# A change to a kernel

A Trainium2 kernel in raw Bass. Each change is traced through the code before it is run; then its result is given, and at the end why.

## The inputs

From the reference program:

~~~python
kernel_name = 'mk_conv_preact_d2_conv_nchw512_r4_cc65c7'
~~~

The reference program's inputs, by name, type and shape:

~~~text
x: float32 [32, 128, 16, 16]
L0_conv_grid1: float32 [128, 12]
L0_conv_base_w1: float32 [16, 128]
L0_conv_spline_w1: float32 [16, 128, 8]
L0_conv_scaler1: float32 [16, 128]
L0_conv_grid2: float32 [16, 12]
L0_conv_base_w2: float32 [128, 16]
L0_conv_spline_w2: float32 [128, 16, 8]
L0_conv_scaler2: float32 [128, 16]
L1_conv_w_pw1: float32 [256, 128]
L1_conv_w_pw2: float32 [128, 256]
L1_conv_star_scale: float32 [1]
L1_conv_star_bias: float32 [1]
L1_conv_rw_fc1_w: float32 [64, 128, 1, 1]
L1_conv_rw_fc1_b: float32 [64]
L1_conv_rw_conv_w: float32 [64, 64, 1, 1]
L1_conv_rw_conv_b: float32 [64]
L1_conv_rw_fc2_w: float32 [1024, 64, 1, 1]
L1_conv_rw_fc2_b: float32 [1024]
L1_conv_sp_fc1_w: float32 [64, 128, 3, 3]
L1_conv_sp_fc1_b: float32 [64]
L1_conv_sp_fc2_w: float32 [1024, 64, 3, 3]
L1_conv_sp_fc2_b: float32 [1024]
L1_conv_complex_weights: float32 [16, 9, 4, 2]
L1_conv_spatial_weights: float32 [16, 16, 4]
~~~

## The kernel

This version passes the check below. Parts that the changes do not touch are left out, as marked.

~~~python
from contextlib import ExitStack
import numpy as np
import concourse.bass as bass
from concourse import mybir
F32 = mybir.dt.float32
F16 = mybir.dt.float16
BF16 = mybir.dt.bfloat16
I32 = mybir.dt.int32
ALU = mybir.AluOpType
ACT = mybir.ActivationFunctionType
AX = mybir.AxisListType.X
P = 128
NB = 32
C = 128
SIDE = 16
HW = SIDE * SIDE
MED = 2 * C
NF = 4
HID = 64
TAPS = 9
PAD = SIDE + 2
KH = 16
KNOTS = 12
ORDER = 3
NK = KNOTS - 1 - ORDER
GROUP = 4
EPS = 1e-5
FMAX = 3.4028235e38
IT = 4
NIT = NB // IT
PAIRS = 5
GROUPS = 6
LEFT_PART = [0, 0, 0, 1, 1, 2]
RIGHT_PART = [0, 1, 2, 0, 1, 0]
X_CHUNKS = 8
HALF = NB // 2
def pair_tap(p):
    return min(2 * p, TAPS - 2)
def slots():
    inner = range(1, SIDE // 2)
    half = SIDE // 2
    found = [((0, 0), (0, half)), ((half, 0), (half, half))]
    for first in (0, 1):
        for ky in range(first, SIDE, 2):
            found += [((ky, kx), (ky, kx)) for kx in inner]
        for ky in range(first, half, 2):
            if ky:
                found += [((ky, kx), (ky, kx)) for kx in (0, half)]
    assert len(found) == P
    return found
# ... lines 51 to 78 left out
class Steps:
    def __init__(self, eng, sem):
        self.eng, self.sem, self.base, self.n = eng, sem, 0, 0
    def did(self, ins):
        ins.then_inc(self.sem, 1)
        self.n += 1
    def settle(self):
        self.eng.wait_ge(self.sem, self.base + self.n)
    def then(self, ins):
        self.did(ins)
        self.settle()
    def enter(self, start, i, per):
        self.base, self.n = start + i * per, 0
    def leave(self, start, rounds, per):
        assert self.n == per, self.n
        self.base, self.n = start + rounds * per, 0
EARLY = {"ident": P, "group": P, "grid1": KNOTS, "spline1": NK * KH, "base1": KH, "scaler1": KH}
KAN2 = {"grid2": KNOTS, "spline2": NK * C, "base2": C, "scaler2": C}
LATER = {"conv": TAPS * HID, "rw1": HID, "pw1": MED, "rwc": P, "pw2": MED, "logit_bias": 16, "hidden_bias": 3,
         "star": 2, "forward": 4 * 64, "inverse": 2 * P, "pixel_filters": 2 * NF}
SYM = {"sym": 4 * 2 * P, "filters": 2 * 2 * NF}
def columns(pack, name):
    lo = sum(list(pack.values())[:list(pack).index(name)])
    return slice(lo, lo + pack[name])
def build(nc, x, early, kan2, later, sym, branch_r, branch_s, out):
    ctx = ExitStack()
    with ctx:
        def sb(name, shape, dt=F32):
            return ctx.enter_context(nc.sbuf_tensor(name, shape, dt))
        def ps(name, shape, dt=F32):
            return ctx.enter_context(nc.psum_tensor(name, shape, dt))
        def sem(name):
            return ctx.enter_context(nc.semaphore(name))
        x_all = sb("x_all", [P, NB, HW])
# ... lines 113 to 117 left out
        def of(tensor, pack, name):
            return tensor[:, columns(pack, name)]
# ... lines 120 to 146 left out
        ident_b = sb("ident_b", [P, P], BF16)
        coef = sb("coef", [P, 4, NB])
        eps = sb("eps", [P, 1])
        filters = sb("filters", [P, 512], BF16)
# ... lines 151 to 167 left out
        k_rhs = sb("k_rhs", [P, NK + 1, NB])
        zpads = sb("zpads", [P, 2, 2, IT, PAD, PAD], F16)
        zpad = [zpads[:, u] for u in range(2)]
        z32 = sb("z32", [P, IT, HW])
        r1 = sb("r1", [P, 512])
        s1 = sb("s1", [P, 2, SIDE, SIDE])
        r2 = sb("r2", [P, 2, HW], BF16)
        r2_pair = sb("r2_pair", [P, 2])
        r2_sum = sb("r2_sum", [P, NIT, 2])
        rows = sb("rows", [P, 3, 2, SIDE])
        win = sb("win", [P, 3, 3, NIT, 2])
        win_p = sb("win_p", [P, PAIRS, NB])
        r2_p = sb("r2_p", [HID, NB])
# ... lines 181 to 199 left out
        mixed_pixel = bank[3].rearrange("p (m s) -> p m s", m=2)
        in_x = [sem(f"in_x{n}") for n in range(X_CHUNKS)]
        in_early, in_kan2, in_later, in_sym, in_branch = (sem(n) for n in (
            "in_early", "in_kan2", "in_later", "in_sym", "in_branch"))
        zeroed, const_set, kan_w_ready, inv_ready = (sem(n) for n in ("zeroed", "const_set", "kan_w_ready", "inv_ready"))
        dve_step, pool_step = sem("dve_step"), sem("pool_step")
        max_cols, max_rows, max_diag, max_done, max_ready = (sem(n) for n in (
            "max_cols", "max_rows", "max_diag", "max_done", "max_ready"))
        scaled, split_hi, split_lo = sem("scaled"), sem("split_hi"), sem("split_lo")
        filt_done, filt_copied, filt_cols, filt_ready = (sem(n) for n in ("filt_done", "filt_copied", "filt_cols", "filt_ready"))
        dist_ready, rel_ready, gm_in, gm_out, var_ready, std_ready, kan_in, kan_sig, kan_rhs, kan_done, coef_ready = (
            [sem(f"{name}{half}") for half in range(2)] for name in (
                "dist_ready", "rel_ready", "gm_in", "gm_out", "var_ready", "std_ready", "kan_in", "kan_sig",
                "kan_rhs", "kan_done", "coef_ready"))
        tables_set = sem("tables_set")
        zh_ready, zl_ready, z_kept = sem("zh_ready"), sem("zl_ready"), sem("z_kept")
        rw1_done, conv_done, rwc_done = sem("rw1_done"), sem("conv_done"), sem("rwc_done")
        r1_ready, s1_ready, r2_ready = sem("r1_ready"), sem("s1_ready"), sem("r2_ready")
        r2_kept, win_ready = sem("r2_kept"), sem("win_ready")
        sums_ready, logits_done, copied, turned, soft_in, soft_exp = (sem(n) for n in (
            "sums_ready", "logits_done", "copied", "turned", "soft_in", "soft_exp"))
        rt_ready, rt_dup, rt_done, rt_out = sem("rt_ready"), sem("rt_dup"), sem("rt_done"), sem("rt_out")
        v_done, relu_ready, sq_ready, xp_ready, eo_ready = (sem(n) for n in (
            "v_done", "relu_ready", "sq_ready", "xp_ready", "eo_ready"))
        dft_done, xt_done, w_done, spec_ready, sw_ready = (sem(n) for n in (
            "dft_done", "xt_done", "w_done", "spec_ready", "sw_ready"))
        terms_ready, prod_ready, qt_ready, y_done, y_ready = (sem(n) for n in (
            "terms_ready", "prod_ready", "qt_ready", "y_done", "y_ready"))
        sp_done, sp_added, folded_done, folded_ready, waves_ready, fin_ready, stored = (sem(n) for n in (
            "sp_done", "sp_added", "folded_done", "folded_ready", "waves_ready", "fin_ready", "stored"))
        def one(ap, n):
            if isinstance(n, int):
                return ap[:, n]
            return ap[:, bass.ds(n, 1)].squeeze(1)
        def half_of(half):
            return slice(half * HALF, (half + 1) * HALF)
        kan_bank = [bank[6], bank[7]]
        gm_var, gm_mean, kan_hid, kan_out = ([b[:, n * HALF:(n + 1) * HALF] for b in kan_bank] for n in (0, 2, 4, 6))
        block = ctx.enter_context(nc.Block())
        @block.sync
        def _(sp):
            k = NB // X_CHUNKS
            def load(n):
                sp.dma_start(x_all[:, n * k:(n + 1) * k, :],
                             x[n * k:(n + 1) * k].rearrange("b c h w -> c b (h w)")).then_inc(in_x[n], 16)
            sp.dma_start(early_sb[:, :], early).then_inc(in_early, 16)
# ... lines 246 to 252 left out
            out_v = out.rearrange("b c h w -> c b (h w)")
            with sp.Fori(0, NB) as i:
                sp.wait_ge(fin_ready, i + 1)
                sp.dma_start(one(out_v, i), one(x_all, i)).then_inc(stored, 16)
            sp.wait_ge(stored, 16 * NB)
        @block.gpsimd
        def _(pool):
# ... lines 260 to 266 left out
            pool.tensor_tensor(kan2_t[:, 0:NK, :], kan2_t[:, 0:NK, :],
                               scaler2_sb.unsqueeze(1).broadcast_to([KH, NK, C]), ALU.mult).then_inc(kan_w_ready, 1)
            pool.wait_ge(filt_copied, 1)
            pool.wait_ge(in_later, 16)
# ... lines 271 to 276 left out
            for g in range(GROUPS):
                for branch in range(2):
                    sides = slice(2 * branch, 2 * branch + 2)
                    col = g * 8 + (1 - branch) * NF
                    pool.tensor_copy(f_cols[:, sides, col:col + NF], f_part[:, RIGHT_PART[g], sides, :]).then_inc(filt_cols, 1)
            def places(half, layer):
                n = (C, KH)[layer]
                images = half_of(half)
                pool.wait_ge(inv_ready, 2)
                pool.wait_ge(dist_ready[half], layer + 1)
                for k in range(1, ORDER + 1):
                    m = KNOTS - k
                    pool.tensor_tensor(k_rel[0:n, k - 1, 0:m, images], k_dist[0:n, 0:m, images],
                                       k_inv[0:n, layer, k - 1, 0:m].unsqueeze(2).broadcast_to([n, m, HALF]), ALU.mult).then_inc(rel_ready[half], 1)
            places(0, 0)
            pool.wait_ge(split_hi, 1)
            pool.tensor_tensor(split_l[:, :], split_src, split_h[:, :], ALU.subtract).then_inc(split_lo, 1)
            places(0, 1)
            places(1, 0)
            places(1, 1)
            pool.memset(rt_cols[:, :, :, :], 0.0).then_inc(zeroed, 1)
            def products(i):
                pool.wait_ge(terms_ready, 3 * i + 3)
                if not isinstance(i, int) or i >= 1:
                    pool.wait_ge(y_done, i)
                halved = [t[:, :, :, :].rearrange("p m a (o s) -> p m a o s", o=2) for t in (t_re, t_im)]
                pool.tensor_tensor(prod[:, :, :, 0, :], halved[0][:, :, 0], halved[1][:, :, 1], ALU.subtract).then_inc(prod_ready, 1)
                pool.tensor_tensor(prod[:, :, :, 1, :], halved[0][:, :, 1], halved[1][:, :, 0], ALU.add).then_inc(prod_ready, 1)
            def unfold(i):
                pool.wait_ge(folded_ready, i + 1)
                if not isinstance(i, int) or i >= 1:
                    pool.wait_ge(fin_ready, i)
                pool.tensor_tensor(waves[:, 0, :], folded[:, 0, :], folded[:, 1, :], ALU.add).then_inc(waves_ready, 1)
                pool.tensor_tensor(waves[:, 1, :], folded[:, 0, :], folded[:, 1, :], ALU.subtract).then_inc(waves_ready, 1)
                pool.wait_ge(waves_ready, 2 * i + 2)
                pool.wait_ge(sp_added, i + 1)
                pool.tensor_tensor(one(x_all, i), one(x_all, i), waves[:, :, :].rearrange("p u s -> p (u s)"), ALU.add).then_inc(fin_ready, 1)
            products(0)
            products(1)
            unfold(0)
            with pool.Fori(2, NB) as i:
                products(i)
                unfold(i - 1)
            unfold(NB - 1)
        @block.scalar
        def _(act):
# ... lines 323 to 328 left out
            act.activation(f_res[:, 0:2, :], bank[5][:, 0:2 * NF].rearrange("p (a f) -> p a f", a=2), ACT.Identity).then_inc(filt_copied, 1)
            def deviation(half, n):
                act.wait_ge(const_set, 1)
                act.wait_ge(var_ready[half], n)
                act.activation(small[:, 0, half_of(half)], gm_var[half], ACT.Sqrt, bias=eps[:, 0:1]).then_inc(std_ready[half], 1)
            def sigmoid_sum(half, layer):
                n, sums = ((KH, kan_hid), (C, kan_out))[layer]
                act.wait_ge(kan_done[half], layer + 1)
                act.activation(k_in[0:n, 1, half_of(half)], sums[half][0:n, :], ACT.Sigmoid).then_inc(kan_sig[half], 1)
            def sigmoid_in(half, layer):
                n = (C, KH)[layer]
                act.wait_ge(kan_in[half], layer + 1)
                act.activation(k_in[0:n, 1, half_of(half)], k_in[0:n, 0, half_of(half)], ACT.Sigmoid).then_inc(kan_sig[half], 1)
            deviation(0, 1)
            sigmoid_in(0, 0)
            act.wait_ge(max_ready, 1)
            for n, span in enumerate(spans):
                act.activation(later_sb[:, span], later_sb[:, span], ACT.Identity, scale=w_inv[:, n:n + 1]).then_inc(scaled, 1)
            act.wait_ge(scaled, 3)
            act.activation(split_h[:, :], split_src, ACT.Identity).then_inc(split_hi, 1)
            sigmoid_sum(0, 0)
            sigmoid_in(0, 1)
            act.wait_ge(filt_done, 2)
            act.activation(filters[:, :], bank[4].bitcast(BF16)[:, 0:512], ACT.Identity).then_inc(filt_ready, 1)
            sigmoid_sum(0, 1)
            deviation(0, 2)
            def z_high(it, u):
                if not isinstance(it, int) or it >= 2:
                    act.wait_ge(conv_done, it - 1)
                    act.wait_ge(rw1_done, it - 1)
                    act.wait_ge(z_kept, 2 * it - 2)
                for k in range(IT):
                    b = it * IT + k
                    act.activation(zpad[u][:, 0, k, 1:SIDE + 1, 1:SIDE + 1],
                                   one(x_all, b).rearrange("p (h w) -> p h w", w=SIDE), ACT.Identity,
                                   bias=one(coef[:, 3, :].unsqueeze(2), b),
                                   scale=one(coef[:, 2, :].unsqueeze(2), b)).then_inc(zh_ready, 1)
            def hidden(it, u):
                act.wait_ge(rw1_done, it + 1)
                if not isinstance(it, int) or it >= 1:
                    act.wait_ge(rwc_done, it)
                act.activation(r1[:, :], bank[2 + u], ACT.Relu, bias=bias_col[:, 1:2], scale=w_max[:, 1:2]).then_inc(r1_ready, 1)
                act.wait_ge(conv_done, it + 1)
                if not isinstance(it, int) or it >= 1:
                    act.wait_ge(win_ready, it)
                    act.wait_ge(r2_kept, it)
                act.activation(s1[:, :, :, :].rearrange("p j h w -> p (j h w)"), bank[u], ACT.Relu,
                               bias=bias_col[:, 0:1], scale=w_max[:, 0:1]).then_inc(s1_ready, 1)
                act.wait_ge(rwc_done, it + 1)
                if not isinstance(it, int) or it >= 1:
                    act.wait_ge(r2_ready, 2 * it)
                for j in range(2):
                    act.activation(r2[:, j, :], bank[5 + u][:, j * HW:(j + 1) * HW], ACT.Relu,
                                   bias=bias_col[:, 2:3], accum_out=r2_pair[:, j:j + 1]).then_inc(r2_ready, 1)
            act.wait_ge(zeroed, 2)
            act.wait_ge(coef_ready[0], 1)
            z_high(0, 0)
            z_high(1, 1)
            deviation(1, 1)
            sigmoid_in(1, 0)
            hidden(0, 0)
            sigmoid_sum(1, 0)
            sigmoid_in(1, 1)
            z_high(2, 0)
            sigmoid_sum(1, 1)
            deviation(1, 2)
            act.wait_ge(coef_ready[1], 1)
            with act.Fori(1, 3) as j:
                hidden(2 * j - 1, 1)
                z_high(2 * j + 1, 1)
                hidden(2 * j, 0)
                z_high(2 * j + 2, 0)
            def logits_copy(half):
                act.wait_ge(logits_done, half + 1)
                if half:
                    act.wait_ge(turned, 1)
                act.activation(by_image[:, :, :].rearrange("p s m -> p (s m)"), bank[7 - half], ACT.Identity).then_inc(copied, 1)
            def exponentials(half):
                act.wait_ge(soft_in, half + 1)
                act.activation(logit, logit, ACT.Exp).then_inc(soft_exp, 1)
            def repeated_parts(half):
                for g in range(GROUPS):
                    part = LEFT_PART[g]
                    if g != LEFT_PART.index(part):
                        act.wait_ge(rt_ready, 3 * half + part + 1)
                        act.activation(rt_cols[:, half * HALF:(half + 1) * HALF, :, g * 8:g * 8 + 8].rearrange("p b m c -> p c m b"),
                                       rt_part[part][:, :, :].rearrange("p (c m) b -> p c m b", m=2), ACT.Identity).then_inc(rt_dup, 1)
            def relu_square(i):
                act.wait_ge(v_done, i + 1)
                if not isinstance(i, int) or i >= 1:
                    act.wait_ge(sq_ready, i)
                act.activation(relu_v[:, :], bank[0], ACT.Relu, scale=w_max[:, 2:3]).then_inc(relu_ready, 1)
                act.wait_ge(relu_ready, i + 1)
                if not isinstance(i, int) or i >= 1:
                    act.wait_ge(xp_ready, i)
                act.activation(sq_v[:, :], relu_v[:, :], ACT.Square).then_inc(sq_ready, 1)
            def spectrum(i):
                act.wait_ge(dft_done, i + 1)
                if not isinstance(i, int) or i >= 1:
                    act.wait_ge(terms_ready, 3 * i)
                act.activation(spec[:, :, :, :].rearrange("p m a s -> p (m a s)"), bank[2], ACT.Identity).then_inc(spec_ready, 1)
            def spatial_mix(i):
                act.wait_ge(w_done, i + 1)
                if not isinstance(i, int) or i >= 1:
                    act.wait_ge(qt_ready, i)
                act.activation(swt[:, :, :], mixed_pixel, ACT.Identity).then_inc(sw_ready, 1)
            def route_copy(i):
                act.wait_ge(rt_done, i + 1)
                if not isinstance(i, int) or i >= 1:
                    act.wait_ge(w_done, i)
                act.activation(route[:, :, :], bank[7][:, 0:2 * P].rearrange("p (m c) -> p m c", m=2), ACT.Identity).then_inc(rt_out, 1)
            def y_copy(i):
                act.wait_ge(y_done, i + 1)
                if not isinstance(i, int) or i >= 1:
                    act.wait_ge(folded_done, i)
                act.activation(y_sb[:, :, :].rearrange("p a d -> p (a d)"), bank[1][:, 0:2 * C], ACT.Identity).then_inc(y_ready, 1)
            def folded_copy(i):
                act.wait_ge(folded_done, i + 1)
                if not isinstance(i, int) or i >= 1:
                    act.wait_ge(waves_ready, 2 * i)
                act.activation(folded[:, :, :].rearrange("p u s -> p (u s)"), bank[7][:, 2 * P:], ACT.Identity).then_inc(folded_ready, 1)
            hidden(5, 1)
            logits_copy(0)
            z_high(7, 1)
            hidden(6, 0)
            exponentials(0)
# ... lines 455 to 470 left out
            def round_of(i):
                relu_square(i + 2)
                spectrum(i + 1)
                spatial_mix(i + 1)
                route_copy(i + 2)
                y_copy(i)
                folded_copy(i)
            repeated_parts(1)
            with act.Fori(1, NB - 2) as i:
                round_of(i)
            spectrum(NB - 1)
# ... lines 482 to 487 left out
        def _(dve):
# ... lines 489 to 493 left out
            tt(kan1_t[:, 0:NK, :], kan1_t[:, 0:NK, :],
               scaler1_sb.unsqueeze(1).broadcast_to([C, NK, KH]), ALU.mult).then_inc(kan_w_ready, 1)
            dve.tensor_copy(ident_b[:, :], ident).then_inc(const_set, 1)
            def inverses(layer, n, grid):
                for k in range(1, ORDER + 1):
                    steps.did(tt(k_den[0:n, layer, k - 1, 0:KNOTS - k], grid[:, k:KNOTS], grid[:, 0:KNOTS - k], ALU.subtract))
                steps.settle()
                for k in range(1, ORDER + 1):
                    last = dve.reciprocal(k_inv[0:n, layer, k - 1, 0:KNOTS - k], k_den[0:n, layer, k - 1, 0:KNOTS - k])
                    if k < ORDER:
                        steps.did(last)
                last.then_inc(inv_ready, 1)
# ... lines 506 to 508 left out
            def statistics(n):
                dve.wait_ge(in_x[n], 16)
                for b in range(n * NB // X_CHUNKS, (n + 1) * NB // X_CHUNKS):
                    steps.did(dve.bn_stats(stats[:, b, :], x_all[:, b, :]))
            t0, t1, t2, t3, t4, t5 = (small[:, n, :] for n in range(1, 7))
            def channel_stats(half):
                images = half_of(half)
                m_e, m_o, v_e, v_o = (stats[:, images, n] for n in (1, 4, 2, 5))
                steps.settle()
                steps.did(tt(t0[:, images], m_e, m_o, ALU.add))
                steps.did(tt(t1[:, images], m_e, m_o, ALU.subtract))
                steps.did(tt(t2[:, images], v_e, v_o, ALU.add))
                steps.settle()
                dve.tensor_scalar(mean[:, images], t0[:, images], 0.5, None, ALU.mult).then_inc(gm_in[half], 1)
                steps.then(dve.scalar_tensor_tensor(out=t3[:, images], in0=t1[:, images], scalar=0.25, in1=t1[:, images],
                                                    op0=ALU.mult, op1=ALU.mult))
                steps.did(dve.scalar_tensor_tensor(out=var[:, images], in0=t2[:, images], scalar=1.0 / HW, in1=t3[:, images],
                                                   op0=ALU.mult, op1=ALU.add))
                dve.wait_ge(gm_in[half], 1)
            def group_spread(half, n):
                images = half_of(half)
                dve.wait_ge(gm_out[half], n)
                steps.did(dve.tensor_copy(g_mean[:, images], gm_mean[half]))
                steps.then(tt(t0[:, images], mean[:, images], gm_mean[half], ALU.subtract))
                steps.then(tt(t4[:, images], t0[:, images], t0[:, images], ALU.mult))
                tt(t5[:, images], t4[:, images], var[:, images], ALU.add).then_inc(gm_in[half], 1)
            def inverse_deviation(half, n):
                images = half_of(half)
                dve.wait_ge(std_ready[half], n)
                steps.then(dve.reciprocal(small[:, 7, images], small[:, 0, images]))
            def kan_input(half):
                images = half_of(half)
                inverse_deviation(half, 1)
                steps.then(tt(t1[:, images], t0[:, images], small[:, 7, images], ALU.mult))
                steps.did(tt(nan_mask[:, images], t1[:, images], t1[:, images], ALU.is_equal))
                steps.then(dve.memset(t2[:, images], 0.0))
                steps.then(dve.copy_predicated(t2[:, images], nan_mask[:, images], t1[:, images]))
                dve.tensor_scalar(k_in[:, 0, images], t2[:, images], FMAX, -FMAX, ALU.min, ALU.max).then_inc(kan_in[half], 1)
                dve.wait_ge(kan_in[half], 1)
            def kan_layer(half, layer):
                n, grid = ((C, grid1_sb), (KH, grid2_sb))[layer]
                images = half_of(half)
                s = k_in[0:n, 0, images].unsqueeze(1)
                full = [n, KNOTS, HALF]
                tt(k_dist[0:n, :, images], s.broadcast_to(full), grid.unsqueeze(2).broadcast_to(full), ALU.subtract).then_inc(dist_ready[half], 1)
                dve.wait_ge(dist_ready[half], layer + 1)
                steps.then(dve.tensor_scalar(k_ge[0:n, :, images], k_dist[0:n, :, images], 0.0, None, ALU.is_ge))
                steps.then(dve.scalar_tensor_tensor(out=k_bas[0:n, :, images], in0=k_dist[0:n, 1:KNOTS, images], scalar=0.0,
                                                    in1=k_ge[0:n, 0:KNOTS - 1, images], op0=ALU.is_lt, op1=ALU.mult))
                for k in range(1, ORDER + 1):
                    m = KNOTS - k
                    dve.wait_ge(rel_ready[half], ORDER * layer + k)
                    steps.then(tt(k_t[0:n, 0:m, images], k_rel[0:n, k - 1, 0:m, images], k_bas[0:n, 0:m, images], ALU.mult))
                    steps.then(tt(k_u[0:n, 0:m - 1, images], k_t[0:n, 0:m - 1, images], k_t[0:n, 1:m, images], ALU.subtract))
                    if k < ORDER:
                        steps.then(tt(k_bas[0:n, 0:m - 1, images], k_u[0:n, 0:m - 1, images], k_bas[0:n, 1:m, images], ALU.add))
                    else:
                        tt(k_rhs[0:n, 0:NK, images], k_u[0:n, 0:NK, images], k_bas[0:n, 1:m, images], ALU.add).then_inc(kan_rhs[half], 1)
                dve.wait_ge(kan_sig[half], 1 + 2 * layer)
                tt(k_rhs[0:n, NK, images], k_in[0:n, 0, images], k_in[0:n, 1, images], ALU.mult).then_inc(kan_rhs[half], 1)
            def kan_hidden(half):
                images = half_of(half)
                dve.wait_ge(kan_sig[half], 2)
                tt(k_in[0:KH, 0, images], kan_hid[half][0:KH, :], k_in[0:KH, 1, images], ALU.mult).then_inc(kan_in[half], 1)
                dve.wait_ge(kan_in[half], 2)
            def image_coefficients(half):
                ca, cb = (coef[:, n, half_of(half)] for n in range(2))
                images = half_of(half)
                dve.wait_ge(kan_sig[half], 4)
                steps.then(tt(t1[:, images], k_in[:, 1, images], small[:, 7, images], ALU.mult))
                steps.did(dve.tensor_scalar(ca, t1[:, images], 1.0, None, ALU.add))
                steps.then(dve.scalar_tensor_tensor(out=cb, in0=g_mean[:, images], scalar=-1.0, in1=t1[:, images], op0=ALU.mult, op1=ALU.mult))
                steps.did(tt(t2[:, images], ca, mean[:, images], ALU.mult))
                steps.then(tt(t3[:, images], ca, ca, ALU.mult))
                steps.did(tt(var[:, images], t3[:, images], var[:, images], ALU.mult))
                tt(mean[:, images], t2[:, images], cb, ALU.add).then_inc(gm_in[half], 1)
                dve.wait_ge(gm_in[half], 3)
                steps.settle()
            def z_coefficients(half):
                images = half_of(half)
                ca, cb, cza, czb = (coef[:, n, images] for n in range(4))
                inverse_deviation(half, 2)
                steps.did(tt(cza, ca, small[:, 7, images], ALU.mult))
                steps.then(tt(t1[:, images], cb, g_mean[:, images], ALU.subtract))
                tt(czb, t1[:, images], small[:, 7, images], ALU.mult).then_inc(coef_ready[half], 1)
                dve.wait_ge(coef_ready[half], 1)
            for n in range(X_CHUNKS // 2):
# ... lines 596 to 598 left out
            dve.wait_ge(in_later, 16)
            for n, span in enumerate(spans):
                dve.tensor_reduce(maxima[:, n:n + 1], later_sb[:, span], AX, ALU.max, apply_absolute_value=True).then_inc(max_cols, 1)
            kan_input(0)
# ... lines 603 to 605 left out
            dve.tensor_scalar(maxima_d[:, :], ident[0:3, 0:3], maxima_t[:, 0:1], None, ALU.mult).then_inc(max_diag, 1)
            statistics(4)
            dve.wait_ge(max_done, 1)
            steps.then(dve.tensor_scalar(w_max[:, :], bank[0][:, 256:259], 1e-30, None, ALU.max))
            dve.reciprocal(w_inv[:, :], w_max[:, :]).then_inc(max_ready, 1)
            kan_hidden(0)
            kan_layer(0, 1)
            statistics(5)
            image_coefficients(0)
            statistics(6)
            group_spread(0, 2)
            statistics(7)
            channel_stats(1)
            z_coefficients(0)
            group_spread(1, 1)
            ca, cb, cza, czb = (coef[:, n, :] for n in range(4))
            def z_low(it, u):
                base = it * IT
                for k in range(IT):
                    steps.did(dve.tensor_scalar(z32[:, k, :], one(x_all, base + k), one(cza.unsqueeze(2), base + k),
                                                one(czb.unsqueeze(2), base + k), ALU.mult, ALU.add))
                steps.settle()
                dve.wait_ge(zh_ready, base + IT)
                inner = zpad[u][:, :, :, 1:SIDE + 1, 1:SIDE + 1]
                z4 = z32[:, :, :].rearrange("p k (h w) -> p k h w", w=SIDE)
                tt(inner[:, 1], z4, inner[:, 0], ALU.subtract).then_inc(zl_ready, 1)
                for k in range(IT):
                    steps.did(dve.tensor_scalar(one(x_all, base + k), one(x_all, base + k), one(ca.unsqueeze(2), base + k),
                                                one(cb.unsqueeze(2), base + k), ALU.mult, ALU.add))
                steps.settle()
                dve.wait_ge(zl_ready, it + 1)
                kept = z_all[:, bass.ds(base, IT), :, :] if not isinstance(base, int) else z_all[:, base:base + IT, :, :]
                for part in range(2):
                    dve.tensor_copy(kept[:, :, part, :].rearrange("p k (h w) -> p k h w", w=SIDE),
                                    inner[:, part]).then_inc(z_kept, 1)
            def windows(it):
                dve.wait_ge(s1_ready, it + 1)
                flat = s1[:, :, :, :].rearrange("p j h w -> p (j h) w")
                mid = rows[:, 1, :, :].rearrange("p j h -> p (j h)")
                steps.then(dve.tensor_reduce(mid, flat, AX, ALU.add))
                steps.did(tt(rows[:, 0, :, :], rows[:, 1, :, :], s1[:, :, :, SIDE - 1], ALU.subtract))
                steps.then(tt(rows[:, 2, :, :], rows[:, 1, :, :], s1[:, :, :, 0], ALU.subtract))
                def at(ky):
                    w = win[:, ky]
                    return w[:, :, it, :] if isinstance(it, int) else w[:, :, bass.ds(it, 1), :].squeeze(2)
                steps.then(dve.tensor_reduce(at(1), rows[:, :, :, :], AX, ALU.add))
                steps.did(tt(at(0), at(1), rows[:, :, :, SIDE - 1], ALU.subtract))
                tt(at(2), at(1), rows[:, :, :, 0], ALU.subtract).then_inc(win_ready, 1)
                dve.wait_ge(win_ready, it + 1)
                steps.settle()
                dve.wait_ge(r2_ready, 2 * it + 2)
                dve.tensor_copy(one(r2_sum, it), r2_pair[:, :]).then_inc(r2_kept, 1)
            z_low(0, 0)
            z_low(1, 1)
            kan_input(1)
            kan_layer(1, 0)
            windows(0)
            kan_hidden(1)
            kan_layer(1, 1)
            z_low(2, 0)
            image_coefficients(1)
            group_spread(1, 2)
            z_coefficients(1)
            start = steps.base + steps.n
            per = 2 * (2 * IT + 5)
            with dve.Fori(1, 3) as j:
                steps.enter(start - per, j, per)
                windows(2 * j - 1)
                z_low(2 * j + 1, 1)
                windows(2 * j)
                z_low(2 * j + 2, 0)
            steps.leave(start, 2, per)
            def image_sums(half):
                dve.wait_ge(zeroed, 4)
                if half:
                    dve.wait_ge(logits_done, 1)
                its = slice(half * NIT // 2, (half + 1) * NIT // 2)
                dve.wait_ge(r2_kept, its.stop)
                win_b = win_p[:, :, :].rearrange("p q (n g j) -> p q n g j", g=2, j=2)[:, :, its]
                taps = win[:, :, :, :, :].rearrange("p a b n j -> p (a b) n j")[:, :, its]
                r2_b = r2_p[:, :].rearrange("p (n g j) -> p n g j", g=2, j=2)[:, its]
                for g in range(2):
                    rows_g = slice(HID * g, HID * g + HID)
                    for u in range(2):
                        rows_u = slice(HID * u, HID * u + HID)
                        dve.tensor_scalar(win_b[rows_u, 0:4, :, g, :], taps[rows_g, u:8:2], 1.0 / HW, None, ALU.mult).then_inc(sums_ready, 1)
                    dve.tensor_scalar(win_b[HID:P, 4, :, g, :], taps[rows_g, 8], 1.0 / HW, None, ALU.mult).then_inc(sums_ready, 1)
                    dve.tensor_scalar(r2_b[:, :, g, :], r2_sum[rows_g, its, :], 1.0 / HW, None, ALU.mult).then_inc(sums_ready, 1)
            by_filter = logit.rearrange("p (s f m) b -> p s f (m b)", s=2, f=NF)
            over = [P, 2, NF, 2 * HALF]
            sm = rt_max[:, 0:2, :]
            def logits(half):
                dve.wait_ge(turned, half + 1)
                steps.then(tt(logit, bank[7 - half][:, 0:16 * HALF].rearrange("p (t b) -> p t b", b=HALF),
                              bias_t.unsqueeze(2).broadcast_to([P, 16, HALF]), ALU.add))
                steps.then(dve.tensor_reduce(sm, by_filter.rearrange("p s f q -> p s q f"), AX, ALU.max))
                tt(by_filter, by_filter, sm.unsqueeze(2).broadcast_to(over), ALU.subtract).then_inc(soft_in, 1)
            def routing(half):
                dve.wait_ge(soft_exp, half + 1)
                steps.then(dve.tensor_reduce(sm, by_filter.rearrange("p s f q -> p s q f"), AX, ALU.add))
                steps.then(dve.reciprocal(rt_max[:, 2:4, :], sm))
                steps.then(tt(by_filter, by_filter, rt_max[:, 2:4, :].unsqueeze(2).broadcast_to(over), ALU.mult))
                dve.wait_ge(zeroed, 6)
                if half:
                    dve.wait_ge(rt_dup, 3)
                src = logit
                for part in range(3):
                    g = LEFT_PART.index(part)
                    own = rt_cols[:, half * HALF:(half + 1) * HALF, :, g * 8:g * 8 + 8].rearrange("p b m c -> p c m b")
                    if part < 2:
                        dve.tensor_copy(rt_part[part][:, :, :], src).then_inc(rt_ready, 1)
                        dve.wait_ge(rt_ready, 3 * half + part + 1)
                        steps.did(dve.tensor_copy(own, rt_part[part][:, :, :].rearrange("p (c m) b -> p c m b", m=2)))
                        steps.then(tt(rt_res, src, rt_part[part][:, :, :], ALU.subtract))
                        src = rt_res
                    else:
                        dve.tensor_copy(own, src.rearrange("p (c m) b -> p c m b", m=2)).then_inc(rt_ready, 1)
            def halves(i):
                dve.wait_ge(sq_ready, i + 1)
                if not isinstance(i, int) or i >= 1:
                    dve.wait_ge(xt_done, i)
                dve.tensor_scalar(xp.rearrange("p t m -> p (t m)"), sq_v, star[:, 0:1],
                                  star[:, 1:2], ALU.mult, ALU.add).then_inc(xp_ready, 1)
                dve.wait_ge(xp_ready, i + 1)
                if not isinstance(i, int) or i >= 1:
                    dve.wait_ge(dft_done, i)
                    dve.wait_ge(eo_ready, i)
                steps.did(tt(eo[:, 0, :], xp[:, 0, :], xp[:, 1, :], ALU.add))
                steps.settle()
                tt(eo[:, 1, :], xp[:, 0, :], xp[:, 1, :], ALU.subtract).then_inc(eo_ready, 1)
            def terms(i):
                dve.wait_ge(spec_ready, i + 1)
                dve.wait_ge(w_done, i + 1)
                if not isinstance(i, int) or i >= 1:
                    dve.wait_ge(prod_ready, 2 * i)
                wide_shape = [P, 2, 2, P - 2]
                tt(t_re[:, :, :, 2:P], spec[:, :, :, 2:P], mixed_slot[:, :, 0, 2:P].unsqueeze(2).broadcast_to(wide_shape), ALU.mult).then_inc(terms_ready, 1)
                tt(t_im[:, :, :, 2:P], spec[:, :, :, 2:P], mixed_slot[:, :, 1, 2:P].unsqueeze(2).broadcast_to(wide_shape), ALU.mult).then_inc(terms_ready, 1)
                tt(t_re[:, :, :, 0:2], spec[:, :, :, 0:2], mixed_slot[:, :, :, 0:2], ALU.mult).then_inc(terms_ready, 1)
            def spatial(i):
                dve.wait_ge(sw_ready, i + 1)
                dve.wait_ge(xt_done, i + 1)
                if not isinstance(i, int) or i >= 1:
                    dve.wait_ge(sp_done, i)
                tt(qt[:, :, :], bank[5].rearrange("p (m s) -> p m s", m=2), swt[:, :, :], ALU.mult).then_inc(qt_ready, 1)
            def finish(i):
                dve.wait_ge(sp_done, i + 1)
                tt(one(x_all, i), bank[6][:, 0:HW], one(x_all, i), ALU.add).then_inc(sp_added, 1)
            image_sums(0)
            windows(5)
            z_low(7, 1)
            logits(0)
            windows(6)
            routing(0)
            halves(0)
            windows(7)
            image_sums(1)
            terms(0)
            halves(1)
            spatial(0)
            terms(1)
            logits(1)
            halves(2)
            spatial(1)
            finish(0)
            routing(1)
            def round_of(i):
                terms(i + 1)
                halves(i + 2)
                spatial(i + 1)
                finish(i)
            start = steps.base + steps.n
            with dve.Fori(1, NB - 2) as i:
                steps.enter(start - 1, i, 1)
                round_of(i)
            steps.leave(start, NB - 3, 1)
            terms(NB - 1)
            spatial(NB - 1)
            finish(NB - 2)
            finish(NB - 1)
        @block.tensor
        def _(pe):
            mm = pe.matmul
            def turn(dst, src, n):
                return pe.transpose(dst, src, ident[0:n, 0:n])
# ... lines 791 to 797 left out
            def group_means(half, n):
                pe.wait_ge(gm_in[half], 2 * n - 1)
                mm(gm_mean[half], group, mean[:, half_of(half)], start=True, stop=True).then_inc(gm_out[half], 1)
            def group_variances(half, n):
                pe.wait_ge(gm_in[half], 2 * n)
                mm(gm_var[half], group, small[:, 6, half_of(half)], start=True, stop=True).then_inc(var_ready[half], 1)
            def kan_sums(half, layer):
                n, w, dst, outputs = ((C, kan1_t, kan_hid[half], KH), (KH, kan2_t, kan_out[half], C))[layer]
                pe.wait_ge(kan_w_ready, 2)
                for k in range(NK + 1):
                    if k in (0, NK):
                        pe.wait_ge(kan_rhs[half], 2 * layer + 1 + k // NK)
                    for o in range(0, outputs, 32):
                        outs = slice(o, min(o + 32, outputs))
                        last = mm(dst[outs, :], w[:, k, outs], k_rhs[0:n, k, half_of(half)], start=(k == 0), stop=(k == NK))
                last.then_inc(kan_done[half], 1)
            pe.wait_ge(in_early, 16)
            group_means(0, 1)
            pe.wait_ge(max_cols, 3)
            turn(bank[0][0:3, 128:256], maxima[:, :], P).then_inc(max_rows, 1)
            group_variances(0, 1)
            kan_sums(0, 0)
            pe.wait_ge(max_diag, 1)
            pe.wait_ge(const_set, 3)
            mm(bank[0][:, 256:259], ones[:, :], maxima_d[:, :], start=True, stop=True).then_inc(max_done, 1)
            pe.wait_ge(filt_cols, 2 * GROUPS)
            for n in range(4):
                last = pe.transpose(bank[4].bitcast(BF16)[:, n * P:(n + 1) * P], f_cols[:, n, :], ident_b[:, :])
            last.then_inc(filt_done, 1)
            kan_sums(0, 1)
            group_means(0, 2)
            group_variances(0, 2)
            group_means(1, 1)
            group_variances(1, 1)
            pe.wait_ge(split_lo, 1)
            passes = ((conv_h, 0), (conv_l, 0), (conv_h, 1))
            def pointwise(it, u):
                pe.wait_ge(zl_ready, it + 1)
                if not isinstance(it, int) or it >= 2:
                    pe.wait_ge(r1_ready, it - 1)
                    pe.wait_ge(s1_ready, it - 1)
                    pe.wait_ge(r2_ready, 2 * it - 2)
                for n, (w, part) in enumerate(passes):
                    for g in range(2):
                        last = mm(bank[2 + u][HID * g:HID * g + HID, :], w[:, TAPS, :],
                                  zpad[u][:, part, 2 * g:2 * g + 2, 1:SIDE + 1, 1:SIDE + 1], start=(n == 0), stop=(n == 2))
                last.then_inc(rw1_done, 1)
            def taps(u, n):
                w, part = passes[n]
                for t in range(TAPS):
                    dy, dx = divmod(t, 3)
                    for g in range(2):
                        last = mm(bank[u][HID * g:HID * g + HID, :], w[:, t, :],
                                  zpad[u][:, part, 2 * g:2 * g + 2, dy:dy + SIDE, dx:dx + SIDE],
                                  start=(n == 0 and t == 0), stop=(n == 2 and t == TAPS - 1))
                if n == 2:
                    last.then_inc(conv_done, 1)
            def second_pointwise(it, u):
                pe.wait_ge(r1_ready, it + 1)
                mm(bank[5 + u], rwc_t, r1[:, :], start=True, stop=True).then_inc(rwc_done, 1)
            def branches(it, u):
                pointwise(it, u)
                for n in range(3):
                    taps(u, n)
                second_pointwise(it, u)
            pointwise(0, 0)
            taps(0, 0)
            taps(0, 1)
            kan_sums(1, 0)
            taps(0, 2)
            second_pointwise(0, 0)
            pointwise(1, 1)
            taps(1, 0)
            kan_sums(1, 1)
            taps(1, 1)
            group_means(1, 2)
            taps(1, 2)
            group_variances(1, 2)
            second_pointwise(1, 1)
            with pe.Fori(1, 3) as j:
                branches(2 * j, 0)
                branches(2 * j + 1, 1)
            def logits(half):
                pe.wait_ge(in_branch, 32)
                pe.wait_ge(sums_ready, 8 * (half + 1))
                for p in range(PAIRS):
                    for f in range(NF):
                        mm(bank[7 - half][NB * f:NB * f + NB, 0:MED], win_p[:, p, :], sp_t[:, p, f, :],
                           start=(p == 0), stop=(p == PAIRS - 1))
                for f in range(NF):
                    last = mm(bank[7 - half][NB * f:NB * f + NB, MED:2 * MED], r2_p[:, :], rwf_t[:, f, :], start=True, stop=True)
                last.then_inc(logits_done, 1)
            def turn_logits(half):
                pe.wait_ge(copied, half + 1)
                dst = bank[7 - half][:, 0:16 * HALF].rearrange("p (s f m b) -> p s m f b", s=2, f=NF, m=2)
                pick = ident.rearrange("p (f b) -> p f b", f=NF)[:, :, half * HALF:(half + 1) * HALF]
                for s in range(2):
                    for m in range(2):
                        last = mm(dst[:, s, m], by_image[:, s, m * P:(m + 1) * P], pick, start=True, stop=True)
                last.then_inc(turned, 1)
            logits(0)
            branches(6, 0)
            def expand(i):
                if not isinstance(i, int) or i >= 1:
                    pe.wait_ge(relu_ready, i)
                z = one(z_all, i)
                for t in range(2):
                    cols = slice(t * P, (t + 1) * P)
                    for n, (part, w) in enumerate(((0, pw1_h), (1, pw1_h), (0, pw1_l))):
                        last = mm(bank[0][:, t * MED:(t + 1) * MED], z[:, part, cols], w, start=(n == 0), stop=(n == 2))
                last.then_inc(v_done, 1)
            def transform(i):
# ... lines 910 to 920 left out
                for m in range(2):
                    for t in range(2):
                        last = turn(bank[5][:, m * HW + t * P:m * HW + (t + 1) * P], xp[:, t, m * P:(m + 1) * P], P)
                last.then_inc(xt_done, 1)
            def mix(i):
                pe.wait_ge(rt_out, i + 1)
                if not isinstance(i, int) or i >= 1:
                    pe.wait_ge(terms_ready, 3 * i)
                    pe.wait_ge(sw_ready, i)
                for m in range(2):
                    for side in range(2):
                        last = mm(bank[4 - side][:, m * HW:(m + 1) * HW], route[:, m, :], filters[:, side * HW:(side + 1) * HW],
                                  start=True, stop=True)
                last.then_inc(w_done, 1)
            def turn_route(i):
                if isinstance(i, int) and i == 0:
                    pe.wait_ge(rt_ready, 3)
                    pe.wait_ge(rt_dup, 3)
                if not isinstance(i, int) or i >= 1:
                    pe.wait_ge(rt_out, i)
                if not isinstance(i, int) or i >= 3:
                    pe.wait_ge(folded_ready, i - 2)
                cols = one(rt_cols, i)
                for m in range(2):
                    last = mm(bank[7][:, m * P:(m + 1) * P], cols[:, m, :], ident_b[:, :], start=True, stop=True)
                last.then_inc(rt_done, 1)
            def reduce(i):
                pe.wait_ge(prod_ready, 2 * i + 2)
                if not isinstance(i, int) or i >= 1:
                    pe.wait_ge(y_ready, i)
                for odd in range(2):
                    for m in range(2):
                        last = mm(bank[1][:, odd * C:(odd + 1) * C], prod[:, m, odd].rearrange("p a s -> p (a s)"), pw2_t[:, m, :],
                                  start=(m == 0), stop=(m == 1))
                last.then_inc(y_done, 1)
            def compose(i, turned_routes):
# ... lines 957 to 959 left out
                for m in range(2):
                    last = mm(bank[6][:, 0:HW], pw2_t[:, m, :], qt[:, m, :], start=(m == 0), stop=(m == 1))
                last.then_inc(sp_done, 1)
                pe.wait_ge(y_ready, i + 1)
# ... lines 964 to 970 left out
            pe.wait_ge(z_kept, 2)
            pe.wait_ge(s1_ready, NIT - 1)
            expand(0)
            branches(NIT - 1, 1)
            pe.wait_ge(r2_ready, 2 * NIT - 2)
            transform(0)
            pe.wait_ge(soft_in, 1)
# ... lines 978 to 987 left out
            turn_route(2)
            pe.wait_ge(s1_ready, NIT)
            reduce(0)
            pe.wait_ge(soft_in, 2)
            compose(0, 3)
            def round_of(i):
                expand(i + 2)
                transform(i + 1)
                mix(i + 1)
                turn_route(i + 2)
                reduce(i)
                compose(i, i + 3)
# ... lines 1000 to 1011 left out
def packed(pack, rows, parts):
    assert list(parts) == list(pack)
    flat = [np.reshape(parts[name], (rows, pack[name])) for name in pack]
    return np.ascontiguousarray(np.concatenate(flat, axis=1))
# ... lines 1016 to 1046 left out
def kernel(**inputs):
    import concourse.bacc as bacc
    from concourse.bass_utils import run_bass_kernel_spmd
    nc = bacc.Bacc("TRN2", target_bir_lowering=False, num_devices=1)
    arrays, args = {}, []
    for name, a in layout(inputs).items():
        arrays[f"in_{name}"] = a = np.ascontiguousarray(a)
        args.append(nc.dram_tensor(f"in_{name}", a.shape, mybir.dt.from_np(a.dtype), kind="ExternalInput").ap())
    args.append(nc.dram_tensor("out_0", (NB, C, SIDE, SIDE), F32, kind="ExternalOutput").ap())
    build(nc, *args)
    r = run_bass_kernel_spmd(nc, [arrays], core_ids=[0])
    return r.results[0]["out_0"]
~~~

## The check

Each version is built for the chip and then run in the instruction-level simulator with its race detector on. The run must end, and the outputs must be finite and agree with the reference within bounds. A version can fail by a data race, a semaphore race, a deadlock, NaN or inf, wrong values, a read of memory that it has not written, or a refusal by the build. The simulator fills memory that was never written with NaN and refuses most reads of bytes that still belong to an earlier tile.

## Change 1, to the kernel above

~~~diff
--- before.py
+++ after.py
@@ -212,6 +212,7 @@
                 "dist_ready", "rel_ready", "gm_in", "gm_out", "var_ready", "std_ready", "kan_in", "kan_sig",
                 "kan_rhs", "kan_done", "coef_ready"))
         tables_set = sem("tables_set")
+        x1_ready = sem("x1_ready")
         zh_ready, zl_ready, z_kept = sem("zh_ready"), sem("zl_ready"), sem("z_kept")
         rw1_done, conv_done, rwc_done = sem("rw1_done"), sem("conv_done"), sem("rwc_done")
         r1_ready, s1_ready, r2_ready = sem("r1_ready"), sem("s1_ready"), sem("r2_ready")
@@ -289,12 +290,23 @@
                     pool.tensor_tensor(k_rel[0:n, k - 1, 0:m, images], k_dist[0:n, 0:m, images],
                                        k_inv[0:n, layer, k - 1, 0:m].unsqueeze(2).broadcast_to([n, m, HALF]), ALU.mult).then_inc(rel_ready[half], 1)
             places(0, 0)
+            places(0, 1)
             pool.wait_ge(split_hi, 1)
             pool.tensor_tensor(split_l[:, :], split_src, split_h[:, :], ALU.subtract).then_inc(split_lo, 1)
-            places(0, 1)
             places(1, 0)
+            def residual(it):
+                pool.wait_ge(zl_ready, it + 1)
+                images = slice(it * IT, it * IT + IT) if isinstance(it, int) else bass.ds(it * IT, IT)
+                for n, op in enumerate((ALU.mult, ALU.add)):
+                    pool.tensor_tensor(x_all[:, images, :], x_all[:, images, :],
+                                       coef[:, n, images].unsqueeze(2).broadcast_to([P, IT, HW]), op).then_inc(x1_ready, 1)
+                    if n == 0:
+                        pool.wait_ge(x1_ready, 2 * it + 1)
+            residual(0)
             places(1, 1)
             pool.memset(rt_cols[:, :, :, :], 0.0).then_inc(zeroed, 1)
+            with pool.Fori(1, NIT) as it:
+                residual(it)
             def products(i):
                 pool.wait_ge(terms_ready, 3 * i + 3)
                 if not isinstance(i, int) or i >= 1:
@@ -341,13 +353,13 @@
                 act.activation(k_in[0:n, 1, half_of(half)], k_in[0:n, 0, half_of(half)], ACT.Sigmoid).then_inc(kan_sig[half], 1)
             deviation(0, 1)
             sigmoid_in(0, 0)
+            sigmoid_sum(0, 0)
+            sigmoid_in(0, 1)
             act.wait_ge(max_ready, 1)
             for n, span in enumerate(spans):
                 act.activation(later_sb[:, span], later_sb[:, span], ACT.Identity, scale=w_inv[:, n:n + 1]).then_inc(scaled, 1)
             act.wait_ge(scaled, 3)
             act.activation(split_h[:, :], split_src, ACT.Identity).then_inc(split_hi, 1)
-            sigmoid_sum(0, 0)
-            sigmoid_in(0, 1)
             act.wait_ge(filt_done, 2)
             act.activation(filters[:, :], bank[4].bitcast(BF16)[:, 0:512], ACT.Identity).then_inc(filt_ready, 1)
             sigmoid_sum(0, 1)
@@ -383,9 +395,9 @@
             act.wait_ge(zeroed, 2)
             act.wait_ge(coef_ready[0], 1)
             z_high(0, 0)
-            z_high(1, 1)
             deviation(1, 1)
             sigmoid_in(1, 0)
+            z_high(1, 1)
             hidden(0, 0)
             sigmoid_sum(1, 0)
             sigmoid_in(1, 1)
@@ -618,7 +630,7 @@
             channel_stats(1)
             z_coefficients(0)
             group_spread(1, 1)
-            ca, cb, cza, czb = (coef[:, n, :] for n in range(4))
+            cza, czb = coef[:, 2, :], coef[:, 3, :]
             def z_low(it, u):
                 base = it * IT
                 for k in range(IT):
@@ -629,10 +641,6 @@
                 inner = zpad[u][:, :, :, 1:SIDE + 1, 1:SIDE + 1]
                 z4 = z32[:, :, :].rearrange("p k (h w) -> p k h w", w=SIDE)
                 tt(inner[:, 1], z4, inner[:, 0], ALU.subtract).then_inc(zl_ready, 1)
-                for k in range(IT):
-                    steps.did(dve.tensor_scalar(one(x_all, base + k), one(x_all, base + k), one(ca.unsqueeze(2), base + k),
-                                                one(cb.unsqueeze(2), base + k), ALU.mult, ALU.add))
-                steps.settle()
                 dve.wait_ge(zl_ready, it + 1)
                 kept = z_all[:, bass.ds(base, IT), :, :] if not isinstance(base, int) else z_all[:, base:base + IT, :, :]
                 for part in range(2):
@@ -656,18 +664,18 @@
                 dve.wait_ge(r2_ready, 2 * it + 2)
                 dve.tensor_copy(one(r2_sum, it), r2_pair[:, :]).then_inc(r2_kept, 1)
             z_low(0, 0)
-            z_low(1, 1)
             kan_input(1)
             kan_layer(1, 0)
-            windows(0)
+            z_low(1, 1)
             kan_hidden(1)
             kan_layer(1, 1)
+            windows(0)
             z_low(2, 0)
             image_coefficients(1)
             group_spread(1, 2)
             z_coefficients(1)
             start = steps.base + steps.n
-            per = 2 * (2 * IT + 5)
+            per = 2 * (IT + 5)
             with dve.Fori(1, 3) as j:
                 steps.enter(start - per, j, per)
                 windows(2 * j - 1)
@@ -767,6 +775,7 @@
             logits(1)
             halves(2)
             spatial(1)
+            dve.wait_ge(x1_ready, 2 * NIT)
             finish(0)
             routing(1)
             def round_of(i):
@@ -813,9 +822,9 @@
                 last.then_inc(kan_done[half], 1)
             pe.wait_ge(in_early, 16)
             group_means(0, 1)
+            group_variances(0, 1)
             pe.wait_ge(max_cols, 3)
             turn(bank[0][0:3, 128:256], maxima[:, :], P).then_inc(max_rows, 1)
-            group_variances(0, 1)
             kan_sums(0, 0)
             pe.wait_ge(max_diag, 1)
             pe.wait_ge(const_set, 3)
@@ -860,20 +869,16 @@
                 for n in range(3):
                     taps(u, n)
                 second_pointwise(it, u)
-            pointwise(0, 0)
-            taps(0, 0)
-            taps(0, 1)
+            branches(0, 0)
             kan_sums(1, 0)
-            taps(0, 2)
-            second_pointwise(0, 0)
             pointwise(1, 1)
             taps(1, 0)
+            taps(1, 1)
             kan_sums(1, 1)
-            taps(1, 1)
+            taps(1, 2)
+            second_pointwise(1, 1)
             group_means(1, 2)
-            taps(1, 2)
             group_variances(1, 2)
-            second_pointwise(1, 1)
             with pe.Fori(1, 3) as j:
                 branches(2 * j, 0)
                 branches(2 * j + 1, 1)
~~~

### Trace

1. Hunks in order.
 - New semaphore `x1_ready`.
 - Pool: `places(0, 1)` moves ahead of the `split_hi` wait. New `residual(it)` rewrites `x_all` in place from `coef` rows 0 and 1. Trip 0 sits between `places(1, 0)` and `places(1, 1)`, and trips 1..7 run in a `Fori` after the `rt_cols` memset.
 - ACT: `sigmoid_sum(0, 0)` and `sigmoid_in(0, 1)` move ahead of the `max_ready` wait. `z_high(1, 1)` moves after `sigmoid_in(1, 0)`.
 - DVE: `ca`, `cb` aliases dropped; four in-place `x_all` updates and a settle leave `z_low`; `z_low(1, 1)` and `windows(0)` move later; `per` becomes `2 * (IT + 5)`; `x1_ready >= 16` is awaited before `finish(0)`.
 - PE: `group_variances(0, 1)` moves ahead of the `max_cols` wait. The start of the convolutions becomes `branches(0, 0)`, `kan_sums(1, 0)`, `pointwise(1, 1)`, `taps(1, 0)`, `taps(1, 1)`, `kan_sums(1, 1)`, `taps(1, 2)`, `second_pointwise(1, 1)`, `group_means(1, 2)`, `group_variances(1, 2)`.

2. `residual` against readers of `x_all`. Does Pool overwrite an image still being read? For it=0 it waits `zl_ready` 1. That increment follows DVE's `steps.settle()` over the four `z32` reads and `dve.wait_ge(zh_ready, base + IT)` = 4, which covers the four ACT reads. For it=4 the values are `zl_ready` 5 and `zh_ready` 20; for it=7, 8 and 32. The `bn_stats` reads were settled in `channel_stats`. Readers are finished in every trip.

3. `coef` rows 0 and 1. Images 0..15 are written in `image_coefficients(0)`, which ends with `steps.settle()`, before any `zl_ready`. Images 16..31 first matter at it=4, whose `z_low` lies in the j=1 trip, after `image_coefficients(1)`. The operands are fp32 in SBUF, with shape [128, 4, 256] on both sides, which GpSimd can access. Multiply and add are separated by `pool.wait_ge(x1_ready, 2 * it + 1)`: 1, 9 and 15 for it = 0, 4 and 7, while earlier trips supply 0, 8 and 14. So each wait needs its own multiply.

4. Later users of `x_all`. DVE's `finish(0)` comes after `x1_ready` 16, the total from 8 trips of two. This is reached only when all of Pool's adds have finished. `unfold` runs after `sp_added`, and the output DMA after `fin_ready`. No unordered access appears here.

5. DVE counts. `windows` counts five steps (row sum, two row differences, `at(1)`, `at(0)`); `z_low` now counts only the four `z32` operations. Two of each give 2 * (4 + 5) = 18 = `per`. The assert in `leave` holds. `z32` reuse is covered by `dve.wait_ge(zl_ready, it + 1)`.

6. Early reorder on Pool and ACT. `places(0, 1)` needs `dist_ready[0]` 2 from `kan_layer(0, 1)`, which DVE reaches after `kan_hidden(0)` gets `kan_sig[0]` 2. ACT now gives that from `sigmoid_sum(0, 0)` before `max_ready`. `sigmoid_in(0, 1)` waits `kan_in[0]` 2, made by `kan_hidden(0)`. DVE reaches it once PE gives `max_done`, which needs nothing from ACT's scaling. ACT then gets `max_ready` and yields `split_hi` for Pool. No circle.

7. `group_variances(0, 1)` earlier on PE. It needs `gm_in[0]` 2, from DVE's `group_spread(0, 1)`, whose call falls in left-out lines; the span fits statistics, channel statistics and spread before the maxima. `kan_input(0)` consumes its result only after the maxima. The write goes to bank 6, and `group_spread` waits for its PSUM reads before the increment. Nothing printed objects.

8. First convolution round. `branches(0, 0)` needs `zl_ready` 1 and, at its end, `r1_ready` 1. ACT reaches `hidden(0, 0)` after `z_high(0, 0)`, `deviation(1, 1)`, `sigmoid_in(1, 0)` and `z_high(1, 1)`. `deviation(1, 1)` uses `var_ready[1]` 1, already produced before the `split_lo` wait. DVE's `kan_input(1)` feeds `sigmoid_in(1, 0)`. `r1_ready` becomes 1, and PE goes on to `kan_sums(1, 0)`. DVE's `kan_layer(1, 0)` receives its products from `places(1, 0)`, which stands before `residual(0)` on Pool.

9. Middle section. `sigmoid_sum(1, 0)` releases `kan_hidden(1)`; `residual(0)` has its `zl_ready` 1 already, so `places(1, 1)` serves `kan_layer(1, 1)`. PE runs `pointwise(1, 1)` with `zl_ready` 2, then `taps(1, 0)`, `taps(1, 1)`, `kan_sums(1, 1)` and `taps(1, 2)`. `kan_done[1]` is 2 and ACT's `sigmoid_sum(1, 1)` can finish.

10. Next PE call: `second_pointwise(1, 1)` executes `pe.wait_ge(r1_ready, it + 1)`, which is `r1_ready >= 2`. Who gives the second increment? Only `hidden` increments it, at `act.activation(r1[:, :], ...).then_inc(r1_ready, 1)`. `hidden(0, 0)` gave 1. The next is `hidden(2 * j - 1, 1)` with j=1 inside `act.Fori(1, 3)`.

11. What precedes that loop on ACT? The lines are `sigmoid_sum(1, 1)`, `deviation(1, 2)` and `act.wait_ge(coef_ready[1], 1)`. `deviation(1, 2)` executes `act.wait_ge(var_ready[half], n)`, that is `var_ready[1] >= 2`. Its increments come from `group_variances(1, 1)`, giving 1, and `group_variances(1, 2)`, giving 2. The second now stands behind `second_pointwise(1, 1)` on PE.

12. Could another route break this? The ACT wait is on its own in-order instruction stream; the Trainium skill's overview gives each engine its own stream, meeting others only through semaphores. PE's reorder window pulls only weight loads ahead, by the TensorE page, and matmuls stay in program order, so the later group matmul cannot pass. In the old order `group_variances(1, 2)` stood before `second_pointwise(1, 1)`, so the circle was absent.

13. DVE stalls too: `group_spread(1, 2)` waits `gm_out[1] >= 2`, from `group_means(1, 2)`, also behind the PE wait. `coef_ready[1]` therefore stays 0. Pool stops in its new loop at `residual(3)`, since `zl_ready` stays at 3. None of these can release PE or ACT.

14. Weighing. The residual move, its semaphore and the step count hold. The cycle in steps 10 and 11 involves no timing: PE holds at `r1_ready` 1 wanting 2, and ACT holds at `var_ready[1]` 1 wanting 2. It is met on every schedule, before any output is stored. The forecast is a hang. The left-out lines belong to other parts of the queues and do not lie between these calls.

Verdict before the run: it deadlocks (chance of passing: 2 in 100).

### Result

The version deadlocked.

~~~text
DeadlockException: Deadlock detected!
simulate(): machine quiescent with 26 timeline(s) still parked — deadlock:
  core 0 I-1022: parked on SemWait { wait: SyncWait { sync_type: semaphore, id: 138, ant_name: Some("gm_out1"), wait_mode: sem_ge_imm, wait_value: Some(2), wait_reg: None }, receive_overhead_ns: 7 }
  core 0 I-1844: parked on SemWait { wait: SyncWait { sync_type: semaphore, id: 161, ant_name: Some("r1_ready"), wait_mode: sem_ge_imm, wait_value: Some(2), wait_reg: None }, receive_overhead_ns: 29 }
[cut]
~~~

## Trying a fix

Steps 10, 11 and 13 find it: `r1_ready` wanting 2 is PE's `second_pointwise(1, 1)`, and `gm_out1` wanting 2 is DVE's `group_spread(1, 2)`. Both half-1 group matmuls must precede `second_pointwise(1, 1)`; `taps(1, 2)` may stay ahead.

~~~diff
--- before.py
+++ after.py
@@ -877,7 +877,7 @@
             kan_sums(1, 1)
             taps(1, 2)
-            second_pointwise(1, 1)
             group_means(1, 2)
             group_variances(1, 2)
+            second_pointwise(1, 1)
             with pe.Fori(1, 3) as j:
                 branches(2 * j, 0)
~~~

PE can now give `gm_out[1]` 2 and `var_ready[1]` 2, so DVE sets `coef_ready[1]`, ACT enters `hidden(1, 1)`, and `r1_ready` reaches 2. Before that, `z_low(2, 0)` needs only `hidden(0, 0)` and `z_high(2, 0)`, both fed by `branches(0, 0)`. The group outputs use bank 7 and `second_pointwise(1, 1)` bank 6. No count changes. The remaining risk is a hidden race around `residual`, whose waits recount correctly. Chance of passing: 90 in 100.

The patched version passed the check.

The run confirms that the hang is gone and that the hidden race which the forecast weighed did not appear; the patched version was not run on a chip. The patch cures the fault. It gives up only the early place of `second_pointwise(1, 1)`; both group calls stay behind `taps(1, 2)`. "needs only" is false: DVE also passes `kan_hidden(1)` and `kan_layer(1, 1)` first. "must" holds for ACT's present order.

## Why change 1 failed

An increment must not sit behind a wait that needs it through another engine. The code gives this rule. The Trainium skill's overview adds that each engine has its own instruction stream and meets others only through semaphores, and its TensorE page keeps matmuls in program order. Before the change both group calls stood ahead of `second_pointwise(1, 1)`. A chip would therefore hang too (not run).

The trace in hindsight. Steps 10 and 11 decided it, and step 13 foresaw DVE's stop; all three hold. The count of 18 for `per` in step 5 and the `zl_ready` value of 3 in step 13 hold on recount. Step 7 rested partly on a left-out line, the place of the `group_spread(0, 1)` call. The patched version keeps the `residual` move, the `x1_ready` waits and the earlier `group_variances(0, 1)`, so those doubts are settled for the check.

To carry over. When calls on one engine's queue are swapped, take each wait that moved earlier, find the engine that gives its increment, and check whether that engine must first pass a wait that is fed, directly or through further engines, by a call now placed later.
